# Layer norm, graph max, top-2 expert routing and a shared expert

A Trainium2 kernel in raw Bass, and a series of changes to it. Each change is traced through the code, then its result is given.

The kernel runs three `nc.Block()` sections: normalisation, graph and routing for 32 groups of four tiles, then 64 experts on gathered rows, then a shared expert whose result is joined with the gathered expert rows and the residual. In each block PE, ScalarE, VectorE and, in the first, Pool walk the groups with `run_three_stages`, which overlaps stage `a` of one group with `bb` and `c` of the two groups before it. Working buffers come in pairs indexed by `q`, and the pair number is an integer in peeled steps and a loop register inside `Fori`. Inside a block, semaphores order the engines and the transfers: a producer counts up with `then_inc`, a consumer waits for a total that grows with the pair number, and `wait_reuse` and `wait_before` hold a writer until the earlier readers of a buffer or bank have finished.

## The inputs

The reference program's inputs, by name, type and shape:

~~~text
x: float32 [128, 128, 256]
adj: float32 [128, 128]
L0_gnn_b: float32 [128]
L0_ffn_gate_w: float32 [64, 256]
L0_ffn_w1: float32 [64, 256, 128]
L0_ffn_w3: float32 [64, 256, 128]
L0_ffn_w2: float32 [64, 128, 256]
L0_ffn_sw1: float32 [256, 256]
L0_ffn_sw3: float32 [256, 256]
L0_ffn_sw2: float32 [256, 256]
~~~

## The kernel

This version passes the check below. Parts that the changes do not touch are left out, as marked.

~~~python
import concourse.bass as bass
from concourse import mybir
from contextlib import ExitStack
F32 = mybir.dt.float32
F32R = mybir.dt.float32r
BF16 = mybir.dt.bfloat16
FP16 = mybir.dt.float16
U32 = mybir.dt.uint32
ACT = mybir.ActivationFunctionType
ALU = mybir.AluOpType
AX = mybir.AxisListType
P = 128
CAP = 512
TOPK = 2
ROUTE_SCALE = 2.5
EPS = 1e-5
G = 4
REC = 7 * G
def run_three_stages(engine, step, pairs):
    step((0, 0), None, None)
    step((0, 1), (0, 0), None)
    step((1, 0), (0, 1), (0, 0))
    step((1, 1), (1, 0), (0, 1))
    with engine.Fori(1, pairs - 1) as j:
        step((j + 1, 0), (j, 1), (j, 0))
        step((j + 1, 1), (j + 1, 0), (j, 1))
    step(None, (pairs - 1, 1), (pairs - 1, 0))
    step(None, None, (pairs - 1, 1))
def run_pairs(engine, step, pairs):
    for q in range(2):
        step(0, q)
    with engine.Fori(1, pairs) as i:
        for q in range(2):
            step(i, q)
def wait_before(engine, sems, at, n):
    i, q = at
    if q == 1:
        engine.wait_ge(sems[0], (i + 1) * n)
    elif not (isinstance(i, int) and i == 0):
        engine.wait_ge(sems[1], i * n)
def wait_reuse(engine, sem, i, n):
    if not (isinstance(i, int) and i == 0):
        engine.wait_ge(sem, i * n)
def pass_waits(engine, passed):
    engine.sem_inc(passed, 1)
def build(nc, x, adj, b, gate_w, w1, w3, w2, sw1, sw3, sw2, out):
    B, D, N = x.shape
    E, _, H = w1.shape
    SH = sw1.shape[1] // P
    C = N // P
    S = CAP // P
    NG = B // G
    K2 = G * TOPK
    assert D == P and H == P and S == G and C == 2 and SH == 2 and 2 * E == P
    xn_dram = nc.dram_tensor("xn_rows", [B * D, N], F32, kind="Internal").ap()
    y_dram = nc.dram_tensor("slot_rows", [E * CAP, N], F32, kind="Internal").ap()
    ctx = ExitStack()
    with ctx:
        def sb(name, shape, dt):
            return ctx.enter_context(nc.sbuf_tensor(name, shape, dt))
        def sb2(name, shape, dt):
            return [sb(f"{name}{q}", shape, dt) for q in range(2)]
        def sem(name):
            return ctx.enter_context(nc.semaphore(name))
        def sem2(name):
            return [sem(f"{name}{q}") for q in range(2)]
        passed = {engine: sem(f"passed_{engine}") for engine in ("pool", "dve", "pe")}
        bank = [ctx.enter_context(nc.psum_tensor(f"bank{k}", [P, 512], F32)) for k in range(8)]
        ident = sb("ident", [P, P], F32)
# ... lines 70 to 83 left out
        gateT = sb("gateT", [P, C, E], F32)
        bias = sb("bias", [P, 1], F32)
        rec_all = sb("rec_all", [P, NG, REC], F32)
        tok_all = sb("tok_all", [P, NG, 5, G], F32)
        slot_all = sb("slot_all", [P, NG, K2], U32)
        token_of = sb("token_of", [P, E, S], U32)
        x_in = sb2("x_in", [P, G, N], F32)
        xn = sb2("xn", [P, G, N], F32)
        xT_hi = sb2("xT_hi", [P, C, 512], F32R)
        xT_lo = sb2("xT_lo", [P, C, 512], F32R)
        work_a = sb2("work_a", [P, 4096], F32)
        work_b = sb2("work_b", [P, 2048], F32)
# ... lines 96 to 149 left out
        with nc.Block() as block:
            @block.sync
            def _(sp):
                def load(i, q):
                    tile0 = (2 * i + q) * G
                    sp.dma_start(x_in[q][:], x[bass.ds(tile0, G)].rearrange("t d n -> d t n"))\
                        .then_inc(x_loaded[q], 16)
                def store(i, q):
                    sp.wait_ge(ln_done[q], G * (i + 1))
                    row0 = (2 * i + q) * G * D
                    sp.dma_start(xn_dram[bass.ds(row0, G * D)].rearrange("(t d) n -> d t n", t=G), xn[q][:])\
                        .then_inc(xn_stored[q], 16)
                sp.dma_start(adj_raw[:], adj).then_inc(s_raw[0], 16)
                load(0, 0)
                load(0, 1)
                sp.dma_start(gate_raw[:], gate_w).then_inc(s_raw[1], 16)
                sp.dma_start(bias[:], b.rearrange("(d a) -> d a", a=1)).then_inc(s_raw[2], 16)
                with sp.Fori(0, NG // 2 - 1) as i:
                    for q in range(2):
                        store(i, q)
                        load(i + 1, q)
                for q in range(2):
                    store(NG // 2 - 1, q)
                for q in range(2):
                    sp.wait_ge(xn_stored[q], 16 * (NG // 2))
            @block.gpsimd
            def _(pool):
# ... lines 177 to 203 left out
                def step(a, bb, c):
                    if a:
                        i, q = a
                        pool.wait_ge(mv_done[q], G * (i + 1))
                        wait_reuse(pool, ln_done[q], i, G)
                        pool.tensor_tensor(var_eps[q][:], mv[q][:, :, 1], eps[:], ALU.add)\
                            .then_inc(norm_step[q], 1)
                        pool.wait_ge(norm_step[q], 4 * i + 1)
# ... lines 212 to 219 left out
                    if bb:
# ... lines 221 to 223 left out
                        wait_reuse(pool, prefix_done[q], i, 1)
                        pool.tensor_tensor(mask[q][:], onehot[q][:, :, 0, :], onehot[q][:, :, 1, :], ALU.add)\
                            .then_inc(mask_done[q], 1)
                        pool.wait_ge(mask_done[q], i + 1)
                        for t in range(1, G):
                            pool.tensor_tensor(seen[q][:, t, :], seen[q][:, t - 1, :], mask[q][:, t - 1, :],
                                               ALU.add).then_inc(seen_done[q], 1)
                            pool.wait_ge(seen_done[q], G * i + t)
                        wait_before(pool, prefix_done, bb, 1)
                        pool.tensor_tensor(seen[1 - q][:, 0, :], seen[q][:, G - 1, :], mask[q][:, G - 1, :],
                                           ALU.add).then_inc(seen_done[q], 1)
                        wait_reuse(pool, table_done[q], i, 1)
                        pass_waits(pool, passed["pool"])
                        pool.tensor_scalar(tagged[q][:, :, 0, :], oh, part_iota[:, 0:1], None, ALU.mult)\
                            .then_inc(tagged_done[q], 1)
                        group = 2 * i + q
                        pool.tensor_tensor(
                            tagged[q][:, :, 1, :].rearrange("p (t k) e -> p t k e", k=TOPK), onehot[q][:],
                            tile_iota[:, bass.ds(group * G, G)].unsqueeze(2).unsqueeze(3)
                            .to_broadcast([P, G, TOPK, E]), ALU.mult).then_inc(tagged_done[q], 1)
                        pool.wait_ge(seen_done[q], G * (i + 1))
                    if a:
                        i, q = a
                        pool.wait_ge(norm_step[q], 4 * i + 4)
                        pool.tensor_copy(tok_all[:, 2 * i + q, 0:2, :], norm[q][:]).then_inc(norm_saved[q], 1)
                    if c:
                        i, q = c
                        pool.wait_ge(pos_done[q], i + 1)
                        pool.wait_ge(gmax_done[q], G // 2 * (i + 1))
                        pool.tensor_copy(rec_all[:, 2 * i + q, :], rec[q][:]).then_inc(rec_saved[q], 1)
                run_three_stages(pool, step, NG // 2)
            @block.scalar
            def _(act):
                def step(a, bb, c):
                    if a:
                        i, q = a
                        act.wait_ge(norm_step[q], 4 * (i + 1))
                        act.wait_ge(x_loaded[q], 16 * (i + 1))
                        wait_reuse(act, xn_stored[q], i, 16)
                        wait_reuse(act, gnn_done[q], i, G // 2)
                        for t in range(G):
                            act.activation(xn[q][:, t, :], x_in[q][:, t, :], ACT.Identity,
                                           bias=norm[q][:, 1, t:t + 1], scale=norm[q][:, 0, t:t + 1])\
                                .then_inc(ln_done[q], 1)
                        wait_reuse(act, gate_done[q], i, 1)
                        for ch in range(C):
                            act.wait_ge(xnT_done[q], C * i + ch + 1)
                            act.activation(xT[q][:, ch, :], psT[ch][:], ACT.Copy).then_inc(xT_done[q], 1)
                        act.wait_ge(gate_done[q], i + 1)
                        wait_reuse(act, logit_done[q], i, 1)
                        act.activation(logitT[q], psG[0:E, :], ACT.Copy).then_inc(logitT_done[q], 1)
                        act.wait_ge(logit_done[q], i + 1)
                        wait_reuse(act, idx_done[q], i, G)
                        act.activation(score[q], psL[:, 0:G * E].rearrange("p (t e) -> p t e", t=G),
                                       ACT.Sigmoid).then_inc(score_done[q], 1)
                run_three_stages(act, step, NG // 2)
                act.wait_ge(s_table, 1)
                wait_before(act, at_done, (NG // 2, 0), K2)
                act.activation(work_a[0][:, 0:512], psTab[:], ACT.Copy).then_inc(s_tabc, 1)
            @block.vector
            def _(dve):
                dve.wait_ge(s_wT, 2)
                dve.tensor_copy(adjT[:], psA[0][:, 0:P]).then_inc(s_wTc, 1)
                dve.tensor_copy(gateT[:].rearrange("p c e -> p (c e)"), psA[1][:, 0:C * E]).then_inc(s_wTc, 1)
                def step(a, bb, c):
                    if a:
                        i, q = a
                        dve.wait_ge(x_loaded[q], 16 * (i + 1))
                        for t in range(G):
                            dve.bn_stats(stats[q][:, t, :], x_in[q][:, t, :]).then_inc(stats_done[q], 1)
                        wait_reuse(dve, norm_step[q], i, 4)
                        dve.wait_ge(stats_done[q], G * (i + 1))
                        pass_waits(dve, passed["dve"])
                        for t in range(G):
                            dve.bn_aggr(mv[q][:, t, :], stats[q][:, t, :]).then_inc(mv_done[q], 1)
                    if bb:
                        i, q = bb
                        dve.wait_ge(score_done[q], i + 1)
                        wait_reuse(dve, pick_done[q], i, 2)
                        pass_waits(dve, passed["dve"])
                        for t in range(G):
                            dve.max(top8[q][:, t, :], score[q][:, t, :]).then_inc(top_done[q], 1)
                        wait_reuse(dve, rec_saved[q], i, 1)
                        dve.wait_ge(top_done[q], G * (i + 1))
                        dve.tensor_copy(rec[q][:, 0:K2].rearrange("p (t k) -> p t k", k=TOPK),
                                        top8[q][:, :, 0:TOPK]).then_inc(pick_done[q], 1)
                        for t in range(G):
                            dve.max_index(idx8[q][:, t, :], top8[q][:, t, :], score[q][:, t, :])\
                                .then_inc(idx_done[q], 1)
                        dve.wait_ge(idx_done[q], G * (i + 1))
                        dve.tensor_copy(rec[q][:, K2:2 * K2].rearrange("p (t k) -> p t k", k=TOPK),
                                        idx8[q][:, :, 0:TOPK]).then_inc(pick_done[q], 1)
                        dve.wait_ge(pick_done[q], 2 * (i + 1))
                        wait_reuse(dve, tagged_done[q], i, 2)
                        dve.tensor_tensor(onehot[q][:].rearrange("p t k e -> p (t k) e"),
                                          rec[q][:, K2:2 * K2].unsqueeze(2).to_broadcast([P, K2, E]),
                                          expert_iota[:].unsqueeze(1).to_broadcast([P, K2, E]),
                                          ALU.is_equal).then_inc(onehot_done[q], 1)
                    if c:
                        i, q = c
                        dve.wait_ge(prefix_done[q], i + 1)
# ... lines 325 to 330 left out
                        dve.wait_ge(posdot_done[q], i + 1)
                        dve.reduce_sum(rec[q][:, 2 * K2:3 * K2], posdot[:], AX.X).then_inc(pos_done[q], 1)
                        dve.wait_ge(pos_done[q], i + 1)
                        wait_reuse(dve, table_done[q], i, 1)
                        for k in range(K2):
                            dve.tensor_scalar(at_pos[q][:, k, :], slot_iota[:],
                                              rec[q][:, 2 * K2 + k:2 * K2 + k + 1], None, ALU.is_equal)\
                                .then_inc(at_done[q], 1)
                    if bb:
                        i, q = bb
                        for j in range(G // 2):
                            dve.wait_ge(gnn_done[q], G // 2 * i + j + 1)
                            dve.reduce_max(rec[q][:, 3 * K2 + 2 * j:3 * K2 + 2 * j + 2],
                                           psA[j][:].rearrange("p (t n) -> p t n", t=2), AX.X)\
                                .then_inc(gmax_done[q], 1)
                dve.wait_ge(s_const, 17)
                run_three_stages(dve, step, NG // 2)
                for q in range(2):
                    dve.wait_ge(rec_saved[q], NG // 2)
                    dve.wait_ge(norm_saved[q], NG // 2)
                dve.wait_ge(s_raw[2], 16)
                fin = [0]
                def after(ins):
                    fin[0] += 1
                    ins.then_inc(s_fin, 1)
                    dve.wait_ge(s_fin, fin[0])
                for q in range(2):
                    dve.wait_ge(table_done[q], NG // 2)
                fa = work_a[1]
                total = fa[:, 0:B].rearrange("p (g t) -> p g t", t=G)
                kept = fa[:, B:3 * B].rearrange("p (g k) -> p g k", k=K2)
                scaled = fa[:, 3 * B:5 * B].rearrange("p (g k) -> p g k", k=K2)
                clipped = fa[:, 5 * B:7 * B].rearrange("p (g k) -> p g k", k=K2)
                rmax = fa[:, 7 * B:8 * B].rearrange("p (g t) -> p g t", t=G)
                s_of = rec_all[:, :, 0:K2].rearrange("p g (t k) -> p g t k", k=TOPK)
                pos_of = rec_all[:, :, 2 * K2:3 * K2]
                after(dve.tensor_tensor(total, s_of[:, :, :, 0], s_of[:, :, :, 1], ALU.add))
                after(dve.tensor_scalar(total, total, 1e-20, None, ALU.add))
                after(dve.reciprocal(total, total))
                after(dve.tensor_scalar(kept, pos_of, float(CAP), ROUTE_SCALE, ALU.is_lt, ALU.mult))
                after(dve.tensor_tensor(scaled, kept, rec_all[:, :, 0:K2], ALU.mult))
                sc4 = scaled.rearrange("p g (t k) -> p g t k", k=TOPK)
                for k in range(TOPK):
                    after(dve.tensor_tensor(tok_all[:, :, 3 + k, :], sc4[:, :, :, k], total, ALU.mult))
                after(dve.tensor_scalar(clipped, pos_of, float(CAP - 1), None, ALU.min))
                after(dve.scalar_tensor_tensor(slot_all[:], rec_all[:, :, K2:2 * K2], float(CAP), clipped,
                                               ALU.mult, ALU.add))
                after(dve.tensor_scalar(tok_all[:, :, 2, :], rec_all[:, :, 3 * K2:3 * K2 + G], bias[:, 0:1], 0.0,
                                        ALU.add, ALU.max))
                dve.wait_ge(s_join, 1)
                dve.tensor_copy(token_of[:].rearrange("p e s -> p s e"),
                                psA[0][:, 0:S * E].rearrange("p (s e) -> p s e", s=S))
            @block.tensor
            def _(pe):
# ... lines 385 to 393 left out
                def step(a, bb, c):
# ... lines 395 to 413 left out
                    if c:
                        i, q = c
                        pe.wait_ge(at_done[q], K2 * (i + 1))
                        pe.wait_ge(tagged_done[q], 2 * (i + 1))
                        for k in range(K2):
                            last = pe.matmul(psTab[:], tagged[q][:, k].rearrange("p a e -> p (a e)"),
                                             at_pos[q][:, k, :], start=False, stop=False)
                        last.then_inc(table_done[q], 1)
                    if a:
                        i, q = a
                        pe.wait_ge(logitT_done[q], i + 1)
                        wait_before(pe, score_done, a, 1)
                        pass_waits(pe, passed["pe"])
                        for t in range(G):
                            last = pe.transpose(psL[:, t * E:(t + 1) * E], logitT[q][:, t * P:(t + 1) * P],
                                                ident[0:E, 0:E])
                        last.then_inc(logit_done[q], 1)
                    if bb:
                        i, q = bb
                        pe.wait_ge(seen_done[q], G * i + G - 1)
                        wait_before(pe, seen_done, bb, G)
                        wait_before(pe, posdot_done, bb, 1)
                        pe.matmul(psP[:, 0:G * E], before[:], mask[q][:].rearrange("p t e -> p (t e)"),
                                  start=True, stop=False)
                        pe.matmul(psP[:, 0:G * E], ones[:], seen[q][:].rearrange("p t e -> p (t e)"),
                                  start=False, stop=True).then_inc(prefix_done[q], 1)
                run_three_stages(pe, step, NG // 2)
                pe.matmul(psTab[:], zero[:, 0:P], zero[:], start=False, stop=True).then_inc(s_table, 1)
                pe.wait_ge(s_tabc, 1)
                for q in range(2):
                    pe.wait_ge(gmax_done[q], G // 2 * (NG // 2))
                for s in range(S):
                    last = pe.matmul(psA[0][:, s * E:(s + 1) * E], work_a[0][:, s:512:S], join[:],
# ... lines 447 to 449 left out
        w2_raw = [work_a[q][:, 512:768] for q in range(2)]
        w13_hi = sb2("w13_hi", [P, 2, C, H], F32R)
        w13_lo = sb2("w13_lo", [P, 2, C, H], F32R)
        w2_hi = sb2("w2_hi", [P, N], F32R)
        w2_lo = sb2("w2_lo", [P, N], F32R)
        rows = xn
        token_now = sb2("token_now", [P, S], U32)
        silu = [work_b[q][:, 0:512] for q in range(2)]
        hid = [work_b[q][:, 512:1024] for q in range(2)]
        h_hi = sb2("h_hi", [P, SH, 512], F32R)
        h_lo = sb2("h_lo", [P, SH, 512], F32R)
        y_out = x_in
        w13_loaded = sem2("w13_loaded")
        w2_loaded = sem2("w2_loaded")
# ... lines 464 to 466 left out
        w2_lo_done = sem2("w2_lo_done")
        token_set = sem2("token_set")
        gathered = sem2("gathered")
        rowsT_done = sem2("rowsT_done")
        rT_hi_done = sem2("rT_hi_done")
        rT_lo_done = sem2("rT_lo_done")
# ... lines 473 to 489 left out
        with nc.Block() as block:
            @block.sync
            def _(sp):
                def load(i, q):
                    e = 2 * i + q
                    wait_reuse(sp, w13_lo_done[q], i, 1)
                    wait_reuse(sp, w13_hi_done[q], i, 1)
                    for k, w in enumerate((w1, w3)):
                        sp.dma_start(w13_raw[q][:, k].rearrange("p c h -> p (c h)"),
                                     w[e].rearrange("(p c) h -> p (c h)", c=C)).then_inc(w13_loaded[q], 16)
                    wait_reuse(sp, w2_lo_done[q], i, 1)
                    wait_reuse(sp, w2_hi_done[q], i, 1)
                    sp.dma_start(w2_raw[q], w2[e]).then_inc(w2_loaded[q], 16)
                def store(i, q):
                    sp.wait_ge(y_act[q], i + 1)
                    sp.wait_ge(y_dve[q], i + 1)
                    row0 = (2 * i + q) * CAP
                    sp.dma_start(y_dram[bass.ds(row0, CAP)].rearrange("(p s) n -> p (s n)", s=S),
                                 y_out[q][:].rearrange("p s n -> p (s n)")).then_inc(y_stored[q], 16)
                load(0, 0)
                load(0, 1)
                with sp.Fori(0, E // 2 - 1) as i:
                    for q in range(2):
                        load(i + 1, q)
                        store(i, q)
                for q in range(2):
                    store(E // 2 - 1, q)
                for q in range(2):
                    sp.wait_ge(y_stored[q], 16 * (E // 2))
            @block.gpsimd
            def _(pool):
                def step(i, q):
                    wait_reuse(pool, gathered[q], i, 16 * S)
                    pool.tensor_copy(token_now[q][:], token_of[:, 2 * i + q, :]).then_inc(token_set[q], 1)
                    pool.wait_ge(token_set[q], i + 1)
                    wait_reuse(pool, rowsT_done[q], i, C)
                    pass_waits(pool, passed["pool"])
                    for s in range(S):
                        pool.indirect_dma_start(
                            out=rows[q][:, s, :], out_offset=None, in_=xn_dram,
                            in_offset=bass.IndirectOffsetOnAxis(ap=token_now[q][:, s:s + 1], axis=0))\
                            .then_inc(gathered[q], 16)
                run_pairs(pool, step, E // 2)
            @block.tensor
            def _(pe):
                def step(a, bb, c):
                    if a:
                        i, q = a
                        pe.wait_ge(gathered[q], 16 * S * (i + 1))
                        wait_before(pe, rT_hi_done, a, C)
                        wait_before(pe, rT_lo_done, a, C)
                        for ch in range(C):
                            for s in range(S):
                                last = pe.transpose(psT[ch][:, s * P:(s + 1) * P], rows[q][:, s, ch::C], ident[:])
                            last.then_inc(rowsT_done[q], 1)
                    if bb:
                        i, q = bb
# ... lines 547 to 572 left out
            def _(act):
                def step(a, bb, c):
                    if bb:
                        i, q = bb
                        act.wait_ge(g_done[q], i + 1)
                        wait_reuse(act, hid_done[q], i, 1)
                        act.activation(silu[q], psGU[q][0][:], ACT.Silu).then_inc(silu_done[q], 1)
                    if a:
                        i, q = a
                        wait_reuse(act, u_done[q], i, 1)
                        for ch in range(C):
                            act.wait_ge(rowsT_done[q], C * i + ch + 1)
                            act.activation(xT_hi[q][:, ch], psT[ch][:], ACT.Copy).then_inc(rT_hi_done[q], 1)
                        act.wait_ge(w13_loaded[q], 32 * (i + 1))
                        act.activation(w13_hi[q][:], w13_raw[q], ACT.Copy).then_inc(w13_hi_done[q], 1)
                    if bb:
                        i, q = bb
                        act.wait_ge(hid_done[q], i + 1)
                        wait_reuse(act, y_done[q], i, 2)
                        act.activation(h_hi[q][:, 0], hid[q], ACT.Copy).then_inc(h_hi_done[q], 1)
                        act.wait_ge(w2_loaded[q], 16 * (i + 1))
                        act.activation(w2_hi[q][:], w2_raw[q], ACT.Copy).then_inc(w2_hi_done[q], 1)
                    if c:
                        i, q = c
                        act.wait_ge(y_done[q], 2 * i + 1)
                        wait_reuse(act, y_stored[q], i, 16)
                        act.activation(y_out[q][:, 0:2, :].rearrange("p s n -> p (s n)"), psY[0][:], ACT.Copy)\
                            .then_inc(y_act[q], 1)
                run_three_stages(act, step, E // 2)
            @block.vector
            def _(dve):
                def step(a, bb, c):
                    if bb:
                        i, q = bb
                        dve.wait_ge(silu_done[q], i + 1)
                        dve.wait_ge(u_done[q], i + 1)
                        wait_reuse(dve, h_hi_done[q], i, 1)
                        wait_reuse(dve, h_lo_done[q], i, 1)
                        dve.tensor_tensor(hid[q], silu[q], psGU[q][1][:], ALU.mult).then_inc(hid_done[q], 1)
                    if a:
                        i, q = a
                        wait_reuse(dve, u_done[q], i, 1)
                        for ch in range(C):
                            dve.wait_ge(rT_hi_done[q], C * i + ch + 1)
                            dve.tensor_tensor(xT_lo[q][:, ch], psT[ch][:], xT_hi[q][:, ch].bitcast(F32),
                                              ALU.subtract).then_inc(rT_lo_done[q], 1)
                        dve.wait_ge(w13_hi_done[q], i + 1)
                        dve.tensor_tensor(w13_lo[q][:], w13_raw[q], w13_hi[q][:].bitcast(F32), ALU.subtract)\
                            .then_inc(w13_lo_done[q], 1)
                    if bb:
                        i, q = bb
                        dve.wait_ge(h_hi_done[q], i + 1)
                        wait_reuse(dve, y_done[q], i, 2)
                        dve.tensor_tensor(h_lo[q][:, 0], hid[q], h_hi[q][:, 0].bitcast(F32), ALU.subtract)\
                            .then_inc(h_lo_done[q], 1)
                        dve.wait_ge(w2_hi_done[q], i + 1)
                        dve.tensor_tensor(w2_lo[q][:], w2_raw[q], w2_hi[q][:].bitcast(F32), ALU.subtract)\
                            .then_inc(w2_lo_done[q], 1)
                    if c:
                        i, q = c
                        dve.wait_ge(y_done[q], 2 * (i + 1))
                        wait_reuse(dve, y_stored[q], i, 16)
                        dve.tensor_copy(y_out[q][:, 2:4, :].rearrange("p s n -> p (s n)"), psY[1][:])\
                            .then_inc(y_dve[q], 1)
                run_three_stages(dve, step, E // 2)
        sw13_hi = sb("sw13_hi", [P, 2, C, SH, P], F32R)
        sw13_lo = sb("sw13_lo", [P, 2, C, SH, P], F32R)
        sw2_hi = sb("sw2_hi", [P, SH, N], F32R)
        sw2_lo = sb("sw2_lo", [P, SH, N], F32R)
        sw13_raw = work_b[0][:, 0:1024].rearrange("p (w c s h) -> p w c s h", w=2, c=C, s=SH)
        sw2_raw = work_b[0][:, 1024:1536].rearrange("p (s n) -> p s n", s=SH)
        pair_rows = [work_a[q][:, 0:K2 * N].rearrange("p (k n) -> p k n", k=K2) for q in range(2)]
        slot_now = sb2("slot_now", [P, K2], U32)
        tok_now = sb2("tok_now", [P, 5, G], F32)
        res = sb2("res", [P, G, N], F32)
        s_silu = [work_b[q][:, 0:1024].rearrange("p (s t) -> p s t", s=SH) for q in range(2)]
        s_hid = [work_b[q][:, 1024:2048].rearrange("p (s t) -> p s t", s=SH) for q in range(2)]
        sw_loaded = sem("sw_loaded")
        sw_hi_done = sem("sw_hi_done")
        sw_lo_done = sem("sw_lo_done")
        x2_loaded = sem2("x2_loaded")
        now_set = sem2("now_set")
        pair_gathered = sem2("pair_gathered")
        ln2_done = sem2("ln2_done")
        x2T_done = sem2("x2T_done")
        x2T_hi = sem2("x2T_hi")
        x2T_lo = sem2("x2T_lo")
# ... lines 660 to 667 left out
        one_done = sem2("one_done")
        res_done = sem2("res_done")
        res_loaded = sem2("res_loaded")
        out_stored = sem2("out_stored")
        psT, psS, psY = bank[0:2], [bank[2:4], bank[4:6]], bank[6:8]
        with nc.Block() as block:
            @block.sync
            def _(sp):
                def load(i, q):
                    tile0 = (2 * i + q) * G
                    wait_reuse(sp, ln2_done[q], i, G)
                    sp.dma_start(x_in[q][:], x[bass.ds(tile0, G)].rearrange("t d n -> d t n"))\
                        .then_inc(x2_loaded[q], 16)
                def load_residual(i, q):
                    tile0 = (2 * i + q) * G
                    wait_reuse(sp, out_stored[q], i, 16)
                    sp.dma_start(res[q][:], x[bass.ds(tile0, G)].rearrange("t d n -> d t n"))\
                        .then_inc(res_loaded[q], 16)
                def store(i, q):
                    tile0 = (2 * i + q) * G
                    sp.wait_ge(res_done[q], G * (i + 1))
                    sp.dma_start(out[bass.ds(tile0, G)].rearrange("t d n -> d t n"), res[q][:])\
                        .then_inc(out_stored[q], 16)
                for k, w in enumerate((sw1, sw3)):
                    sp.dma_start(sw13_raw[:, k].rearrange("p c s h -> p (c s h)"),
                                 w.rearrange("(p c) h -> p (c h)", c=C)).then_inc(sw_loaded, 16)
                sp.dma_start(sw2_raw, sw2.rearrange("(s p) n -> p s n", s=SH)).then_inc(sw_loaded, 16)
                for q in range(2):
                    load(0, q)
                    load_residual(0, q)
                with sp.Fori(0, NG // 2 - 1) as i:
                    for q in range(2):
                        load(i + 1, q)
                        store(i, q)
                        load_residual(i + 1, q)
                for q in range(2):
                    store(NG // 2 - 1, q)
                for q in range(2):
                    sp.wait_ge(out_stored[q], 16 * (NG // 2))
            @block.gpsimd
            def _(pool):
                def step(i, q):
                    wait_reuse(pool, pair_gathered[q], i, 16 * K2)
                    wait_reuse(pool, res_done[q], i, G)
                    pool.tensor_copy(slot_now[q][:], slot_all[:, 2 * i + q, :]).then_inc(now_set[q], 1)
                    pool.tensor_copy(tok_now[q][:], tok_all[:, 2 * i + q]).then_inc(now_set[q], 1)
                    pool.wait_ge(now_set[q], 2 * (i + 1))
                    pass_waits(pool, passed["pool"])
                    for k in range(K2):
                        pool.indirect_dma_start(
                            out=pair_rows[q][:, k, :], out_offset=None, in_=y_dram,
                            in_offset=bass.IndirectOffsetOnAxis(ap=slot_now[q][:, k:k + 1], axis=0))\
                            .then_inc(pair_gathered[q], 16)
                run_pairs(pool, step, NG // 2)
            @block.scalar
            def _(act):
                act.wait_ge(sw_loaded, 48)
                act.activation(sw13_hi[:].rearrange("p w c s h -> p (w c s h)"), work_b[0][:, 0:1024], ACT.Copy)\
                    .then_inc(sw_hi_done, 1)
                act.activation(sw2_hi[:], sw2_raw, ACT.Copy).then_inc(sw_hi_done, 1)
                def step(a, bb, c):
                    if a:
                        i, q = a
                        act.wait_ge(x2_loaded[q], 16 * (i + 1))
                        wait_reuse(act, x2T_done[q], i, C)
                        for t in range(G):
                            act.activation(xn[q][:, t, :], x_in[q][:, t, :], ACT.Identity,
                                           bias=tok_all[:, 2 * i + q, 1, t:t + 1],
                                           scale=tok_all[:, 2 * i + q, 0, t:t + 1])\
                                .then_inc(ln2_done[q], 1)
                    if bb:
                        i, q = bb
                        act.wait_ge(sw_lo_done, 2)
                        wait_reuse(act, shid_done[q], i, SH)
                        for s in range(SH):
                            act.wait_ge(sg_done[q], SH * i + s + 1)
                            act.activation(s_silu[q][:, s, :], psS[s][0][:], ACT.Silu).then_inc(ssilu_done[q], 1)
                    if a:
                        i, q = a
                        wait_reuse(act, su_done[q], i, SH)
                        for ch in range(C):
                            act.wait_ge(x2T_done[q], C * i + ch + 1)
                            act.activation(xT_hi[q][:, ch], psT[ch][:], ACT.Copy).then_inc(x2T_hi[q], 1)
                    if bb:
                        i, q = bb
                        wait_reuse(act, sy_done[q], i, 2)
                        for s in range(SH):
                            act.wait_ge(shid_done[q], SH * i + s + 1)
                            act.activation(h_hi[q][:, s], s_hid[q][:, s, :], ACT.Copy).then_inc(sh_hi_done[q], 1)
                run_three_stages(act, step, NG // 2)
            @block.vector
            def _(dve):
# ... lines 760 to 765 left out
                def step(a, bb, c):
                    if bb:
                        i, q = bb
                        wait_reuse(dve, sh_lo_done[q], i, SH)
                        wait_reuse(dve, sh_hi_done[q], i, SH)
                        for s in range(SH):
                            dve.wait_ge(ssilu_done[q], SH * i + s + 1)
                            dve.wait_ge(su_done[q], SH * i + s + 1)
                            dve.tensor_tensor(s_hid[q][:, s, :], s_silu[q][:, s, :], psS[s][1][:], ALU.mult)\
                                .then_inc(shid_done[q], 1)
                    if a:
                        i, q = a
                        wait_reuse(dve, su_done[q], i, SH)
                        for ch in range(C):
                            dve.wait_ge(x2T_hi[q], C * i + ch + 1)
                            dve.tensor_tensor(xT_lo[q][:, ch], psT[ch][:], xT_hi[q][:, ch].bitcast(F32),
                                              ALU.subtract).then_inc(x2T_lo[q], 1)
                    if bb:
                        i, q = bb
                        wait_reuse(dve, sy_done[q], i, 2)
                        for s in range(SH):
                            dve.wait_ge(sh_hi_done[q], SH * i + s + 1)
                            dve.tensor_tensor(h_lo[q][:, s], s_hid[q][:, s, :], h_hi[q][:, s].bitcast(F32),
                                              ALU.subtract).then_inc(sh_lo_done[q], 1)
                    if c:
                        i, q = c
                        dve.wait_ge(res_loaded[q], 16 * (i + 1))
                        dve.wait_ge(now_set[q], 2 * (i + 1))
                        for t in range(G):
                            dve.wait_ge(sy_done[q], 2 * i + t // 2 + 1)
                            dve.scalar_tensor_tensor(res[q][:, t, :], psY[t // 2][:, t % 2 * N:(t % 2 + 1) * N],
                                                     tok_now[q][:, 2, t:t + 1], res[q][:, t, :], ALU.add,
                                                     ALU.add).then_inc(base_done[q], 1)
                        dve.wait_ge(pair_gathered[q], 16 * K2 * (i + 1))
                        for k, (ready, done) in enumerate(((base_done, one_done), (one_done, res_done))):
                            for t in range(G):
                                dve.wait_ge(ready[q], G * i + t + 1)
                                dve.scalar_tensor_tensor(res[q][:, t, :], pair_rows[q][:, TOPK * t + k, :],
                                                         tok_now[q][:, 3 + k, t:t + 1], res[q][:, t, :], ALU.mult,
                                                         ALU.add).then_inc(done[q], 1)
                run_three_stages(dve, step, NG // 2)
            @block.tensor
            def _(pe):
                pe.wait_ge(sw_hi_done, 2)
                pe.wait_ge(sw_lo_done, 2)
                def step(a, bb, c):
                    if a:
                        i, q = a
                        pe.wait_ge(ln2_done[q], G * (i + 1))
                        wait_before(pe, x2T_hi, a, C)
                        wait_before(pe, x2T_lo, a, C)
                        for ch in range(C):
                            for t in range(G):
                                last = pe.transpose(psT[ch][:, t * P:(t + 1) * P], xn[q][:, t, ch::C], ident[:])
                            last.then_inc(x2T_done[q], 1)
                    if bb:
                        i, q = bb
                        pe.wait_ge(x2T_hi[q], C * (i + 1))
                        pe.wait_ge(x2T_lo[q], C * (i + 1))
                        wait_before(pe, ssilu_done, bb, SH)
                        wait_before(pe, shid_done, bb, SH)
                        for s in range(SH):
                            for k, done in enumerate((sg_done, su_done)):
                                three_passes(pe, psS[s][k][:], [
                                    ((sw13_hi[:, k, ch, s], sw13_lo[:, k, ch, s]),
                                     (xT_hi[q][:, ch], xT_lo[q][:, ch])) for ch in range(C)]).then_inc(done[q], 1)
                    if c:
                        i, q = c
                        pe.wait_ge(sh_hi_done[q], SH * (i + 1))
                        pe.wait_ge(sh_lo_done[q], SH * (i + 1))
                        wait_before(pe, base_done, c, G)
                        for j in range(2):
                            for t in (2 * j, 2 * j + 1):
                                last = three_passes(pe, psY[j][:, t % 2 * N:(t % 2 + 1) * N], [
                                    ((h_hi[q][:, s, t * P:(t + 1) * P], h_lo[q][:, s, t * P:(t + 1) * P]),
                                     (sw2_hi[:, s], sw2_lo[:, s])) for s in range(SH)])
                            last.then_inc(sy_done[q], 1)
                run_three_stages(pe, step, NG // 2)
_INS = ['x', 'adj', 'L0_gnn_b', 'L0_ffn_gate_w', 'L0_ffn_w1', 'L0_ffn_w3', 'L0_ffn_w2', 'L0_ffn_sw1', 'L0_ffn_sw3',
        'L0_ffn_sw2']
_OUTS = [((128, 128, 256), 'float32')]
def kernel(**inputs):
    import numpy as _np
    import concourse.bacc as _bacc
    from concourse import mybir as _mybir
    from concourse.bass_utils import run_bass_kernel_spmd as _run
    nc = _bacc.Bacc("TRN2", target_bir_lowering=False, num_devices=1)
    arrays, args = {}, []
    for name in _INS:
        a = _np.ascontiguousarray(inputs[name])
        arrays[f"in_{name}_dram"] = a
        args.append(nc.dram_tensor(f"in_{name}_dram", a.shape, _mybir.dt.from_np(a.dtype), kind="ExternalInput").ap())
    for i, (shape, dtype) in enumerate(_OUTS):
        dt = _mybir.dt.from_np(_np.dtype(dtype))
        args.append(nc.dram_tensor(f"out_{i}_dram", shape, dt, kind="ExternalOutput").ap())
# ... lines 861 to 864 left out
~~~

## The check

Each version is built for the chip and then run in the instruction-level simulator with its race detector on. The run must end, and the outputs must be finite and agree with the reference within bounds. A version can fail by a data race (a PSUM bank conflict among them), a semaphore race, a deadlock, NaN or inf, wrong values, a read of memory that it has not written, or a refusal by the build. The simulator fills memory that was never written with NaN and refuses most reads of bytes that still belong to an earlier tile.

## Change 1, to the kernel above

~~~diff
--- before.py
+++ after.py
@@ -19,9 +19,7 @@
 def run_three_stages(engine, step, pairs):
     step((0, 0), None, None)
     step((0, 1), (0, 0), None)
-    step((1, 0), (0, 1), (0, 0))
-    step((1, 1), (1, 0), (0, 1))
-    with engine.Fori(1, pairs - 1) as j:
+    with engine.Fori(0, pairs - 1) as j:
         step((j + 1, 0), (j, 1), (j, 0))
         step((j + 1, 1), (j + 1, 0), (j, 1))
     step(None, (pairs - 1, 1), (pairs - 1, 0))
@@ -706,19 +704,19 @@
                     sp.wait_ge(out_stored[q], 16 * (NG // 2))
             @block.gpsimd
             def _(pool):
-                def step(i, q):
-                    wait_reuse(pool, pair_gathered[q], i, 16 * K2)
-                    wait_reuse(pool, res_done[q], i, G)
-                    pool.tensor_copy(slot_now[q][:], slot_all[:, 2 * i + q, :]).then_inc(now_set[q], 1)
-                    pool.tensor_copy(tok_now[q][:], tok_all[:, 2 * i + q]).then_inc(now_set[q], 1)
-                    pool.wait_ge(now_set[q], 2 * (i + 1))
-                    pass_waits(pool, passed["pool"])
-                    for k in range(K2):
-                        pool.indirect_dma_start(
-                            out=pair_rows[q][:, k, :], out_offset=None, in_=y_dram,
-                            in_offset=bass.IndirectOffsetOnAxis(ap=slot_now[q][:, k:k + 1], axis=0))\
-                            .then_inc(pair_gathered[q], 16)
-                run_pairs(pool, step, NG // 2)
+                with pool.Fori(0, NG // 2) as i:
+                    for q in range(2):
+                        pool.wait_ge(pair_gathered[q], 16 * K2 * i)
+                        pool.wait_ge(res_done[q], G * i)
+                        pool.tensor_copy(slot_now[q][:], slot_all[:, 2 * i + q, :]).then_inc(now_set[q], 1)
+                        pool.tensor_copy(tok_now[q][:], tok_all[:, 2 * i + q]).then_inc(now_set[q], 1)
+                        pool.wait_ge(now_set[q], 2 * (i + 1))
+                        pass_waits(pool, passed["pool"])
+                        for k in range(K2):
+                            pool.indirect_dma_start(
+                                out=pair_rows[q][:, k, :], out_offset=None, in_=y_dram,
+                                in_offset=bass.IndirectOffsetOnAxis(ap=slot_now[q][:, k:k + 1], axis=0))\
+                                .then_inc(pair_gathered[q], 16)
             @block.scalar
             def _(act):
                 act.wait_ge(sw_loaded, 48)
~~~

The change starts the `Fori` of `run_three_stages` at zero, dropping two peeled steps, and writes the last `gpsimd` block as one `Fori` with plain `wait_ge` calls. Two things are to be checked: whether every wait reached with a loop register at zero can be satisfied on that first trip, and whether the new ranges run each stage of each pair exactly once, in the former order.

`wait_reuse` and `wait_before` leave a wait out only when `isinstance(i, int) and i == 0`; for a loop register they emit `wait_ge` with `i * n`, except that `wait_before` at `q == 1` asks for `(i + 1) * n` in either case. With `j` at zero the pairs `(j, 0)` and `(j, 1)` make `i * n` a threshold of 0, which a semaphore that has counted nothing already meets. Thresholds built on `i + 1` have the value they had with the integer 0. In the `gpsimd` loop `16 * K2 * i` and `G * i` are 0 on the first trip; on the second they are 128 and 4, which are the eight gathers and the four `res_done` increments of the trip before.

The two dropped steps are the loop body at `j = 0`. `Fori(0, pairs - 1)` runs `j` from 0 to `pairs - 2`. Stage `a` gets `(0, 0)` and `(0, 1)` peeled, then `(1, 0)` to `(pairs - 1, 1)`. Stage `bb` gets `(0, 0)` peeled, `(0, 1)` to `(pairs - 1, 0)` in the loop and the last in the tail. Stage `c` gets all but the last pair in the loop. Pool's loop visits `(0, 0)`, `(0, 1)`, up to `(15, 1)`, each once, as `run_pairs` did.

Verdict: it passes the check.

Result: the version passed the check.

## Change 2, on top of change 1

~~~diff
--- before.py
+++ after.py
@@ -24,12 +24,6 @@
         step((j + 1, 1), (j + 1, 0), (j, 1))
     step(None, (pairs - 1, 1), (pairs - 1, 0))
     step(None, None, (pairs - 1, 1))
-def run_pairs(engine, step, pairs):
-    for q in range(2):
-        step(0, q)
-    with engine.Fori(1, pairs) as i:
-        for q in range(2):
-            step(i, q)
 def wait_before(engine, sems, at, n):
     i, q = at
     if q == 1:
@@ -516,18 +510,18 @@
                     sp.wait_ge(y_stored[q], 16 * (E // 2))
             @block.gpsimd
             def _(pool):
-                def step(i, q):
-                    wait_reuse(pool, gathered[q], i, 16 * S)
-                    pool.tensor_copy(token_now[q][:], token_of[:, 2 * i + q, :]).then_inc(token_set[q], 1)
-                    pool.wait_ge(token_set[q], i + 1)
-                    wait_reuse(pool, rowsT_done[q], i, C)
-                    pass_waits(pool, passed["pool"])
-                    for s in range(S):
-                        pool.indirect_dma_start(
-                            out=rows[q][:, s, :], out_offset=None, in_=xn_dram,
-                            in_offset=bass.IndirectOffsetOnAxis(ap=token_now[q][:, s:s + 1], axis=0))\
-                            .then_inc(gathered[q], 16)
-                run_pairs(pool, step, E // 2)
+                with pool.Fori(0, E // 2) as i:
+                    for q in range(2):
+                        pool.wait_ge(gathered[q], 16 * S * i)
+                        pool.tensor_copy(token_now[q][:], token_of[:, 2 * i + q, :]).then_inc(token_set[q], 1)
+                        pool.wait_ge(token_set[q], i + 1)
+                        pool.wait_ge(rowsT_done[q], C * i)
+                        pass_waits(pool, passed["pool"])
+                        for s in range(S):
+                            pool.indirect_dma_start(
+                                out=rows[q][:, s, :], out_offset=None, in_=xn_dram,
+                                in_offset=bass.IndirectOffsetOnAxis(ap=token_now[q][:, s:s + 1], axis=0))\
+                                .then_inc(gathered[q], 16)
             @block.tensor
             def _(pe):
                 def step(a, bb, c):
@@ -727,11 +721,11 @@
                     if a:
                         i, q = a
                         act.wait_ge(x2_loaded[q], 16 * (i + 1))
+                        act.wait_ge(now_set[q], 2 * (i + 1))
                         wait_reuse(act, x2T_done[q], i, C)
                         for t in range(G):
                             act.activation(xn[q][:, t, :], x_in[q][:, t, :], ACT.Identity,
-                                           bias=tok_all[:, 2 * i + q, 1, t:t + 1],
-                                           scale=tok_all[:, 2 * i + q, 0, t:t + 1])\
+                                           bias=tok_now[q][:, 1, t:t + 1], scale=tok_now[q][:, 0, t:t + 1])\
                                 .then_inc(ln2_done[q], 1)
                     if bb:
                         i, q = bb
@@ -788,7 +782,6 @@
                     if c:
                         i, q = c
                         dve.wait_ge(res_loaded[q], 16 * (i + 1))
-                        dve.wait_ge(now_set[q], 2 * (i + 1))
                         for t in range(G):
                             dve.wait_ge(sy_done[q], 2 * i + t // 2 + 1)
                             dve.scalar_tensor_tensor(res[q][:, t, :], psY[t // 2][:, t % 2 * N:(t % 2 + 1) * N],
~~~

The change makes the expert gather one `Fori` from zero, and in the last block feeds ScalarE's normalisation from `tok_now` and moves the `now_set` wait from VectorE to ScalarE. Two things are to be checked: whether VectorE's reads of `tok_now` stay ordered after the copy that fills it, and whether `now_set` can reach ScalarE's threshold without work that ScalarE issues later.

Pool's copy into `tok_now[q]` is the second `now_set[q]` increment of a trip, so `2 * (i + 1)` covers it. ScalarE now takes that wait before the activations that raise `ln2_done[q]`. PE's transposes wait for `ln2_done[q]`, ScalarE's `x2T_hi[q]` for those transposes, and the matmuls behind `su_done[q]` for `x2T_hi[q]`. VectorE waits for `su_done[q]` in `bb`, one step before it reaches `c` with the same group, so its reads still follow the copy.

In the step `((1, 0), (0, 1), (0, 0))` ScalarE's `a` asks `now_set[0]` for 4. Pool's first trip brought it to 2. The other two stand behind `pool.wait_ge(res_done[q], G * i)`, which asks `res_done[0]` for 4 on the second trip.

Those four are VectorE's, from `c` with `(0, 0)` in the same step. Before `c`, VectorE's `bb` with `(0, 1)` asks `ssilu_done[1]` for 1. ScalarE adds that in its own `bb`, after the `a` where it is waiting. ScalarE waits for Pool, Pool for VectorE and VectorE for ScalarE, with the counts held at 2, 0 and 0: a deadlock.

Verdict: it deadlocks.

Result: the version deadlocked.

~~~text
DeadlockException: Deadlock detected!
simulate(): machine quiescent with 5 timeline(s) still parked — deadlock:
  Core 0: ACT waits for PL, PL waits for DVE, DVE waits for ACT.
  The program has branches, so an instruction said to be still to come may never run.
  Core 0: ACT is stuck at I-2319 (FusedRegOps, just before kernel.py:727): now_set0 (Sem216) is 2 and must be >= 4. PL I-1548 (TensorCopy, kernel.py:705) adds 1 on each pass of its loop, and PL is stuck in that loop at I-2313; 1 more instruction would add to it.
  Core 0: PL is stuck at I-2313 (FusedRegOps, just before kernel.py:705): res_done0 (Sem246) is 0 and must be >= 4. DVE I-1852 (TensorScalarPtr, kernel.py:794) would add 1, but comes 28 instructions after I-1794, where DVE is stuck; 7 more instructions would add to it.
[cut]
~~~

## Change 3, on top of change 1

~~~diff
--- before.py
+++ after.py
@@ -24,12 +24,6 @@
         step((j + 1, 1), (j + 1, 0), (j, 1))
     step(None, (pairs - 1, 1), (pairs - 1, 0))
     step(None, None, (pairs - 1, 1))
-def run_pairs(engine, step, pairs):
-    for q in range(2):
-        step(0, q)
-    with engine.Fori(1, pairs) as i:
-        for q in range(2):
-            step(i, q)
 def wait_before(engine, sems, at, n):
     i, q = at
     if q == 1:
@@ -516,18 +510,18 @@
                     sp.wait_ge(y_stored[q], 16 * (E // 2))
             @block.gpsimd
             def _(pool):
-                def step(i, q):
-                    wait_reuse(pool, gathered[q], i, 16 * S)
-                    pool.tensor_copy(token_now[q][:], token_of[:, 2 * i + q, :]).then_inc(token_set[q], 1)
-                    pool.wait_ge(token_set[q], i + 1)
-                    wait_reuse(pool, rowsT_done[q], i, C)
-                    pass_waits(pool, passed["pool"])
-                    for s in range(S):
-                        pool.indirect_dma_start(
-                            out=rows[q][:, s, :], out_offset=None, in_=xn_dram,
-                            in_offset=bass.IndirectOffsetOnAxis(ap=token_now[q][:, s:s + 1], axis=0))\
-                            .then_inc(gathered[q], 16)
-                run_pairs(pool, step, E // 2)
+                with pool.Fori(0, E // 2) as i:
+                    for q in range(2):
+                        pool.wait_ge(gathered[q], 16 * S * i)
+                        pool.tensor_copy(token_now[q][:], token_of[:, 2 * i + q, :]).then_inc(token_set[q], 1)
+                        pool.wait_ge(token_set[q], i + 1)
+                        pool.wait_ge(rowsT_done[q], C * i)
+                        pass_waits(pool, passed["pool"])
+                        for s in range(S):
+                            pool.indirect_dma_start(
+                                out=rows[q][:, s, :], out_offset=None, in_=xn_dram,
+                                in_offset=bass.IndirectOffsetOnAxis(ap=token_now[q][:, s:s + 1], axis=0))\
+                                .then_inc(gathered[q], 16)
             @block.tensor
             def _(pe):
                 def step(a, bb, c):
@@ -792,7 +786,7 @@
                         for t in range(G):
                             dve.wait_ge(sy_done[q], 2 * i + t // 2 + 1)
                             dve.scalar_tensor_tensor(res[q][:, t, :], psY[t // 2][:, t % 2 * N:(t % 2 + 1) * N],
-                                                     tok_now[q][:, 2, t:t + 1], res[q][:, t, :], ALU.add,
+                                                     tok_now[q][:, 2, t:t + 1], x_in[q][:, t, :], ALU.add,
                                                      ALU.add).then_inc(base_done[q], 1)
                         dve.wait_ge(pair_gathered[q], 16 * K2 * (i + 1))
                         for k, (ready, done) in enumerate(((base_done, one_done), (one_done, res_done))):
~~~

The change makes the expert gather one `Fori` from zero and takes the residual addend of the `base_done` step from `x_in` instead of `res`. Two things are to be checked: whether `x_in[q]` still holds the tiles of that group when VectorE reads it, and whether the `base_done` writes to `res[q]` are ordered against the `load_residual` and `store` transfers.

`load(i + 1, q)` refills `x_in[q]` and waits only for `ln2_done[q]` to reach `G * (i + 1)`, that is, for ScalarE's normalisation of pair `i`. VectorE reads `x_in[q]` in `c`, two steps later. In that step VectorE's `a` block, for pair `i + 1` with the same `q`, comes first and waits for `x2T_hi[q]`. That count follows PE's transposes, which follow `ln2_done[q]`, which follows ScalarE's wait on `x2_loaded[q]` for the refill. So the refill has landed before `c` reads. The next refill cannot interfere, because `sp` issues it after `store(i, q)` has waited for `res_done[q]`. The read is fully ordered, and what it finds is pair `i + 1`.

On `res[q]`, VectorE first waits for `res_loaded[q]`. `store` waits for `G * (i + 1)` of `res_done`, which comes after `base_done` and `one_done`, and the next `load_residual` waits for `out_stored[q]`. This place holds.

The addend is therefore the input of the group two further on, eight tiles away. Only the last pair, after which nothing refills `x_in`, gets its own tiles; 30 of the 32 groups are stored with wrong values.

Verdict: it gives wrong values.

Result: the version gave wrong values.

~~~text
output 0 (128, 128, 256): relative error 8.714e-02 (under 2e-2 is asked for); farthest at (14, 48, 178): 13.999811172485352 for 6.562883377075195
~~~

## Change 4, on top of change 1

This one passes the check and is taken as given; some later changes start from it.

~~~diff
--- before.py
+++ after.py
@@ -24,12 +24,6 @@
         step((j + 1, 1), (j + 1, 0), (j, 1))
     step(None, (pairs - 1, 1), (pairs - 1, 0))
     step(None, None, (pairs - 1, 1))
-def run_pairs(engine, step, pairs):
-    for q in range(2):
-        step(0, q)
-    with engine.Fori(1, pairs) as i:
-        for q in range(2):
-            step(i, q)
 def wait_before(engine, sems, at, n):
     i, q = at
     if q == 1:
@@ -421,7 +415,6 @@
                         i, q = a
                         pe.wait_ge(logitT_done[q], i + 1)
                         wait_before(pe, score_done, a, 1)
-                        pass_waits(pe, passed["pe"])
                         for t in range(G):
                             last = pe.transpose(psL[:, t * E:(t + 1) * E], logitT[q][:, t * P:(t + 1) * P],
                                                 ident[0:E, 0:E])
@@ -516,18 +509,17 @@
                     sp.wait_ge(y_stored[q], 16 * (E // 2))
             @block.gpsimd
             def _(pool):
-                def step(i, q):
-                    wait_reuse(pool, gathered[q], i, 16 * S)
-                    pool.tensor_copy(token_now[q][:], token_of[:, 2 * i + q, :]).then_inc(token_set[q], 1)
-                    pool.wait_ge(token_set[q], i + 1)
-                    wait_reuse(pool, rowsT_done[q], i, C)
-                    pass_waits(pool, passed["pool"])
-                    for s in range(S):
-                        pool.indirect_dma_start(
-                            out=rows[q][:, s, :], out_offset=None, in_=xn_dram,
-                            in_offset=bass.IndirectOffsetOnAxis(ap=token_now[q][:, s:s + 1], axis=0))\
-                            .then_inc(gathered[q], 16)
-                run_pairs(pool, step, E // 2)
+                with pool.Fori(0, E // 2) as i:
+                    for q in range(2):
+                        pool.wait_ge(gathered[q], 16 * S * i)
+                        pool.tensor_copy(token_now[q][:], token_of[:, 2 * i + q, :]).then_inc(token_set[q], 1)
+                        pool.wait_ge(token_set[q], i + 1)
+                        pool.wait_ge(rowsT_done[q], C * i)
+                        for s in range(S):
+                            pool.indirect_dma_start(
+                                out=rows[q][:, s, :], out_offset=None, in_=xn_dram,
+                                in_offset=bass.IndirectOffsetOnAxis(ap=token_now[q][:, s:s + 1], axis=0))\
+                                .then_inc(gathered[q], 16)
             @block.tensor
             def _(pe):
                 def step(a, bb, c):
@@ -642,7 +634,7 @@
         pair_rows = [work_a[q][:, 0:K2 * N].rearrange("p (k n) -> p k n", k=K2) for q in range(2)]
         slot_now = sb2("slot_now", [P, K2], U32)
         tok_now = sb2("tok_now", [P, 5, G], F32)
-        res = sb2("res", [P, G, N], F32)
+        res = [sb2(f"res{k}", [P, G, N], F32) for k in range(1)][0]
         s_silu = [work_b[q][:, 0:1024].rearrange("p (s t) -> p s t", s=SH) for q in range(2)]
         s_hid = [work_b[q][:, 1024:2048].rearrange("p (s t) -> p s t", s=SH) for q in range(2)]
         sw_loaded = sem("sw_loaded")
~~~

## Change 5, on top of change 4

~~~diff
--- before.py
+++ after.py
@@ -225,7 +225,6 @@
                         pool.tensor_tensor(seen[1 - q][:, 0, :], seen[q][:, G - 1, :], mask[q][:, G - 1, :],
                                            ALU.add).then_inc(seen_done[q], 1)
                         wait_reuse(pool, table_done[q], i, 1)
-                        pass_waits(pool, passed["pool"])
                         pool.tensor_scalar(tagged[q][:, :, 0, :], oh, part_iota[:, 0:1], None, ALU.mult)\
                             .then_inc(tagged_done[q], 1)
                         group = 2 * i + q
@@ -284,24 +283,22 @@
                         for t in range(G):
                             dve.bn_stats(stats[q][:, t, :], x_in[q][:, t, :]).then_inc(stats_done[q], 1)
                         wait_reuse(dve, norm_step[q], i, 4)
-                        dve.wait_ge(stats_done[q], G * (i + 1))
-                        pass_waits(dve, passed["dve"])
                         for t in range(G):
+                            dve.wait_ge(stats_done[q], G * i + t + 1)
                             dve.bn_aggr(mv[q][:, t, :], stats[q][:, t, :]).then_inc(mv_done[q], 1)
                     if bb:
                         i, q = bb
                         dve.wait_ge(score_done[q], i + 1)
                         wait_reuse(dve, pick_done[q], i, 2)
-                        pass_waits(dve, passed["dve"])
                         for t in range(G):
                             dve.max(top8[q][:, t, :], score[q][:, t, :]).then_inc(top_done[q], 1)
+                        for t in range(G):
+                            dve.wait_ge(top_done[q], G * i + t + 1)
+                            dve.max_index(idx8[q][:, t, :], top8[q][:, t, :], score[q][:, t, :])\
+                                .then_inc(idx_done[q], 1)
                         wait_reuse(dve, rec_saved[q], i, 1)
-                        dve.wait_ge(top_done[q], G * (i + 1))
                         dve.tensor_copy(rec[q][:, 0:K2].rearrange("p (t k) -> p t k", k=TOPK),
                                         top8[q][:, :, 0:TOPK]).then_inc(pick_done[q], 1)
-                        for t in range(G):
-                            dve.max_index(idx8[q][:, t, :], top8[q][:, t, :], score[q][:, t, :])\
-                                .then_inc(idx_done[q], 1)
                         dve.wait_ge(idx_done[q], G * (i + 1))
                         dve.tensor_copy(rec[q][:, K2:2 * K2].rearrange("p (t k) -> p t k", k=TOPK),
                                         idx8[q][:, :, 0:TOPK]).then_inc(pick_done[q], 1)
@@ -415,6 +412,7 @@
                         i, q = a
                         pe.wait_ge(logitT_done[q], i + 1)
                         wait_before(pe, score_done, a, 1)
+                        pass_waits(pe, passed["pe"])
                         for t in range(G):
                             last = pe.transpose(psL[:, t * E:(t + 1) * E], logitT[q][:, t * P:(t + 1) * P],
                                                 ident[0:E, 0:E])
@@ -515,6 +513,7 @@
                         pool.tensor_copy(token_now[q][:], token_of[:, 2 * i + q, :]).then_inc(token_set[q], 1)
                         pool.wait_ge(token_set[q], i + 1)
                         pool.wait_ge(rowsT_done[q], C * i)
+                        pass_waits(pool, passed["pool"])
                         for s in range(S):
                             pool.indirect_dma_start(
                                 out=rows[q][:, s, :], out_offset=None, in_=xn_dram,
@@ -634,7 +633,7 @@
         pair_rows = [work_a[q][:, 0:K2 * N].rearrange("p (k n) -> p k n", k=K2) for q in range(2)]
         slot_now = sb2("slot_now", [P, K2], U32)
         tok_now = sb2("tok_now", [P, 5, G], F32)
-        res = [sb2(f"res{k}", [P, G, N], F32) for k in range(1)][0]
+        res = sb2("res", [P, G, N], F32)
         s_silu = [work_b[q][:, 0:1024].rearrange("p (s t) -> p s t", s=SH) for q in range(2)]
         s_hid = [work_b[q][:, 1024:2048].rearrange("p (s t) -> p s t", s=SH) for q in range(2)]
         sw_loaded = sem("sw_loaded")
~~~

The change waits per tile before `bn_aggr` and `max_index`, moves `max_index` ahead of the first `rec` copy, and removes three `pass_waits` calls while restoring two others. Two things are to be checked: whether each partial count of `stats_done` and `top_done` covers the slice read next, and whether the writes to `mv`, `top8`, `rec` and `tagged` still follow the last reads of their old contents.

Each `bn_stats` adds one to `stats_done[q]`, four per trip, and VectorE's queue is strict FIFO by the Trainium skill's PSUM page. The count `G * i + t + 1` therefore covers tiles 0 to `t`, and `bn_aggr` reads tile `t`. `top_done[q]` counts `max` in the same way before `max_index`. Its last threshold is `G * (i + 1)`, ahead of the first `rec` copy, which reads from all four tiles of `top8[q]`.

`mv[q]` is rewritten behind `wait_reuse(dve, norm_step[q], i, 4)`, all four normalisation steps of the trip before. `top8[q]` and `idx8[q]` are rewritten behind `pick_done[q]` at `2 * i`. The second of those two counts comes from the copy issued after `idx_done[q]` reached its full total, so every earlier `max_index` and both copies have finished. `max_index` does not write `rec`; both copies into it still follow `wait_reuse(dve, rec_saved[q], i, 1)`. Pool's first write to `tagged[q]` still follows `table_done[q]` at `i`, set by the last of PE's eight matmuls. The `pass_waits` calls only increment `passed`, and none of these waits moves below its write.

Verdict: it passes the check.

Result: the version passed the check.

## Change 6, to the kernel above

~~~diff
--- before.py
+++ after.py
@@ -518,18 +518,18 @@
                     sp.wait_ge(y_stored[q], 16 * (E // 2))
             @block.gpsimd
             def _(pool):
-                def step(i, q):
-                    wait_reuse(pool, gathered[q], i, 16 * S)
-                    pool.tensor_copy(token_now[q][:], token_of[:, 2 * i + q, :]).then_inc(token_set[q], 1)
-                    pool.wait_ge(token_set[q], i + 1)
-                    wait_reuse(pool, rowsT_done[q], i, C)
-                    pass_waits(pool, passed["pool"])
-                    for s in range(S):
-                        pool.indirect_dma_start(
-                            out=rows[q][:, s, :], out_offset=None, in_=xn_dram,
-                            in_offset=bass.IndirectOffsetOnAxis(ap=token_now[q][:, s:s + 1], axis=0))\
-                            .then_inc(gathered[q], 16)
-                run_pairs(pool, step, E // 2)
+                with pool.Fori(0, E // 2) as i:
+                    for q in range(2):
+                        pool.wait_ge(gathered[q], 16 * S * i)
+                        pool.tensor_copy(token_now[q][:], token_of[:, 2 * i + q, :]).then_inc(token_set[q], 1)
+                        pool.wait_ge(token_set[q], i + 1)
+                        pool.wait_ge(rowsT_done[q], C * i)
+                        pass_waits(pool, passed["pool"])
+                        for s in range(S):
+                            pool.indirect_dma_start(
+                                out=rows[q][:, s, :], out_offset=None, in_=xn_dram,
+                                in_offset=bass.IndirectOffsetOnAxis(ap=token_now[q][:, s:s + 1], axis=0))\
+                                .then_inc(gathered[q], 16)
             @block.tensor
             def _(pe):
                 def step(a, bb, c):
~~~

The change replaces the expert gather's `run_pairs` call with one `Fori` from zero whose reuse waits are plain `wait_ge` calls. Two things are to be checked: whether the waits on `gathered` and `rowsT_done` pass on the first trip with a threshold of zero, and whether later trips rewrite `token_now[q]` and `rows[q]` only after their earlier readers have finished.

On the first trip `16 * S * i` and `C * i` are 0, so `gathered[q]` and `rowsT_done[q]` need no increment at all. The peeled step emitted no wait there, because `wait_reuse` skips integer zero. `token_set[q]` is asked for `i + 1` = 1, which the copy just above it supplies. The 32 trips with two values of `q` cover experts 0 to 63 once, in the order of `run_pairs`.

On trip `i`, `gathered[q]` must be `64 * i` before `token_now[q]` is rewritten. Each earlier trip issued four gathers of 16 on it, and none of a later trip can fill the count, since they are issued only after this wait. By the Trainium skill's DMA page the full count means all data has landed, so the four gathers are done with their indices. `rows[q]` is written again only when `rowsT_done[q]` is `2 * i`. PE adds two per trip, each on the last of four transposes, and PE's matmuls complete in program order, so all eight reads of `rows[q]` have finished.

Verdict: it passes the check.

Result: the version passed the check.

## Change 7, on top of change 4

~~~diff
--- before.py
+++ after.py
@@ -415,6 +415,7 @@
                         i, q = a
                         pe.wait_ge(logitT_done[q], i + 1)
                         wait_before(pe, score_done, a, 1)
+                        pass_waits(pe, passed["pe"])
                         for t in range(G):
                             last = pe.transpose(psL[:, t * E:(t + 1) * E], logitT[q][:, t * P:(t + 1) * P],
                                                 ident[0:E, 0:E])
@@ -515,6 +516,7 @@
                         pool.tensor_copy(token_now[q][:], token_of[:, 2 * i + q, :]).then_inc(token_set[q], 1)
                         pool.wait_ge(token_set[q], i + 1)
                         pool.wait_ge(rowsT_done[q], C * i)
+                        pass_waits(pool, passed["pool"])
                         for s in range(S):
                             pool.indirect_dma_start(
                                 out=rows[q][:, s, :], out_offset=None, in_=xn_dram,
@@ -634,7 +636,7 @@
         pair_rows = [work_a[q][:, 0:K2 * N].rearrange("p (k n) -> p k n", k=K2) for q in range(2)]
         slot_now = sb2("slot_now", [P, K2], U32)
         tok_now = sb2("tok_now", [P, 5, G], F32)
-        res = [sb2(f"res{k}", [P, G, N], F32) for k in range(1)][0]
+        res = sb2("res", [P, G, N], F32)
         s_silu = [work_b[q][:, 0:1024].rearrange("p (s t) -> p s t", s=SH) for q in range(2)]
         s_hid = [work_b[q][:, 1024:2048].rearrange("p (s t) -> p s t", s=SH) for q in range(2)]
         sw_loaded = sem("sw_loaded")
@@ -780,7 +782,6 @@
                     if c:
                         i, q = c
                         dve.wait_ge(res_loaded[q], 16 * (i + 1))
-                        dve.wait_ge(now_set[q], 2 * (i + 1))
                         for t in range(G):
                             dve.wait_ge(sy_done[q], 2 * i + t // 2 + 1)
                             dve.scalar_tensor_tensor(res[q][:, t, :], psY[t // 2][:, t % 2 * N:(t % 2 + 1) * N],
~~~

The change restores two `pass_waits` calls and the plain `res` allocation, and removes VectorE's `now_set` wait before the `base_done` step. Two things are to be checked: whether the next rewrite of `tok_now[q]` waits for all of VectorE's reads of it, and whether a remaining wait orders the `base_done` read of `tok_now[q]` after the copy that fills it.

Pool rewrites `tok_now[q]` after `pool.wait_ge(res_done[q], G * i)`. VectorE reads column 2 in the `base_done` step, column 3 in the `one_done` step and column 4 in the `res_done` step. Each `one_done` instruction waits for its `base_done` count and each `res_done` instruction for its `one_done` count. Four `res_done` counts per trip therefore stand behind all twelve reads, and the rewrite is held back.

In `c`, ahead of the `base_done` read, two waits remain: `res_loaded[q]` and `sy_done[q]`. The first is counted by `sp`'s residual transfer, which waits for `out_stored[q]` and otherwise stands behind `sp` waits on earlier groups. The second is counted by PE, whose inputs go back through VectorE and ScalarE to activations that take bias and scale from `tok_all`. Neither chain contains Pool's copy into `tok_now[q]` for this group. The wait on `pair_gathered[q]`, whose gathers Pool issues after its own `now_set[q]` wait, stands below the `base_done` loop; it covers columns 3 and 4 only.

For the group `(0, 0)` VectorE has waited for no gather of this block yet; for a later group the last gathers it has waited for belong to an earlier group, issued before this copy. The read of `tok_now[q]` in the `base_done` step thus races with Pool's write, and can meet the buffer's previous contents.

Verdict: it fails with a data race.

Result: the version failed with a data race.

~~~text
RaceCondition: Single-core race (core 0)
READ(tok_now0) without proper synchronization with prior op WRITE(tok_now0) which is Pool instruction #760, but this READ is only synchronized with Pool instructions through #758.
Prior Instruction I-1557 :  PL TensorCopy out=[dt.float32@tok_now0_set:[[20, 128], [1, 20]]] in=[dt.float32@tok_all_set:R[Pool_tmp_1562][[640, 128], [1, 20]]]  update:S[now_set0]++1
[cut]
~~~
